# A change to a kernel

A Trainium2 kernel in Tile for eight cores. Each change is traced through the code before it is run; then its result is given, and at the end why.

## The inputs

The reference program's inputs, by name, type and shape, before any split over the cores:

~~~text
x: bfloat16 [8, 512, 32, 32]
L0_conv_Wq: bfloat16 [512, 512]
L0_conv_bq: bfloat16 [512]
L0_conv_Wk: bfloat16 [512, 512]
L0_conv_bk: bfloat16 [512]
L0_conv_Wv: bfloat16 [512, 512]
L0_conv_bv: bfloat16 [512]
L0_conv_Wp: bfloat16 [512, 512]
L0_conv_bp: bfloat16 [512]
L1_conv_g_w: bfloat16 [256, 512]
L1_conv_g_b: bfloat16 [256]
L1_conv_theta_w: bfloat16 [256, 512]
L1_conv_theta_b: bfloat16 [256]
L1_conv_phi_w: bfloat16 [256, 512]
L1_conv_phi_b: bfloat16 [256]
L1_conv_W_w: bfloat16 [512, 256]
L1_conv_W_b: bfloat16 [512]
L1_conv_gamma: bfloat16 [512]
L1_conv_beta: bfloat16 [512]
~~~

## The kernel

This version passes the check below.

~~~python
from contextlib import ExitStack
import concourse.bass as bass
import concourse.tile as tile
from concourse import mybir
from concourse.libnrt import (
    PhysicalAddress,
    get_dma_mask_from_physical,
    logical_to_physical_core_id,
)
from concourse.masks import make_identity
BF = mybir.dt.bfloat16
F32 = mybir.dt.float32
ALU = mybir.AluOpType
ACTF = mybir.ActivationFunctionType
AX = mybir.AxisListType
PE = mybir.EngineType.PE
DVE = mybir.EngineType.DVE
ACT = mybir.EngineType.Activation
POOL = mybir.EngineType.Pool
P = 128
NB = 8
C = 512
N = 1024
HALF = 512
EPS = 1e-5
RZ_LO = 1e-20
RZ_HI = 1e20
M_ALL = NB * N
WARM = 8
def input_shard_spec():
    return {"x": (("core_a", "core_b", "hbm"), None, None, None)}
def kernel(tc, ins, outs):
    nc = tc.nc
    with ExitStack() as ctx:
        _emit(ctx, tc, nc, ins, outs[0])
def _emit(ctx, tc, nc, ins, out):
    cp = ctx.enter_context(tc.tile_pool(name="consts", bufs=1))
    wk = ctx.enter_context(tc.tile_pool(name="work", bufs=2))
    psM = ctx.enter_context(tc.tile_pool(name="psM", bufs=2, space=bass.MemoryType.PSUM))
    psS_ctx = tc.tile_pool(name="psS", bufs=3, space=bass.MemoryType.PSUM)
    psS = psS_ctx.__enter__()
    late_pool = []
    pid = nc.partition_id()
    xin = ins["x"][:].rearrange("b (k p) h w -> p (b k) (h w)", p=P)
    x = cp.tile([P, 4, N], BF, name="x")
    wkT = cp.tile([P, 4, C], BF, name="wkT")
    wqT = cp.tile([P, 4, C], BF, name="wqT")
    wvT = cp.tile([P, 4, C], BF, name="wvT")
    wpT = cp.tile([P, 4, C], BF, name="wpT")
    tpwT = cp.tile([P, 4, C], BF, name="tpwT")
    gwT = cp.tile([P, 4, 256], BF, name="gwT")
    wwT = cp.tile([P, 2, C], BF, name="wwT")
    gwN = cp.tile([P, 2, C], BF, name="gwN")
    def wload(dst, src, lo, hi, base=0):
        nc.sync.dma_start_transpose(out=dst[:, :, base + lo:base + hi], in_=src[lo:hi, :])
    def col(name, key, k, eng):
        t = cp.tile([P, k], BF, name=name + "_b")
        eng.dma_start(out=t[:], in_=ins[key][:].rearrange("(k p) -> p k", p=P))
        return t
    warm = cp.tile([P, HALF], BF, name="warm")
    nc.vector.memset(warm[:], 0.0)
    wload(wkT, ins["L0_conv_Wk"], 0, 128)
    def xload(eng, k, hh):
        eng.dma_start(out=x[:, k:k + 2, hh * HALF:(hh + 1) * HALF], in_=xin[:, k:k + 2, hh * HALF:(hh + 1) * HALF])
    for k, hh in ((0, 0), (2, 0), (0, 1)):
        xload(nc.scalar, k, hh)
    wload(wqT, ins["L0_conv_Wq"], 0, 128)
    xload(nc.sync, 2, 1)
    bv = cp.tile([P, C], BF, name="bv")
    nc.scalar.dma_start(out=bv[:], in_=ins["L0_conv_bv"][:].unsqueeze(0).broadcast_to([P, C]))
    wload(wvT, ins["L0_conv_Wv"], 0, 256)
    wload(wkT, ins["L0_conv_Wk"], 128, 256)
    wload(wqT, ins["L0_conv_Wq"], 128, 256)
    wload(wkT, ins["L0_conv_Wk"], 256, 512)
    wload(wqT, ins["L0_conv_Wq"], 256, 512)
    wload(wvT, ins["L0_conv_Wv"], 256, 512)
    wload(wpT, ins["L0_conv_Wp"], 0, 512)
    wload(tpwT, ins["L1_conv_theta_w"], 0, 256)
    wload(tpwT, ins["L1_conv_phi_w"], 0, 256, base=256)
    wload(gwT, ins["L1_conv_g_w"], 0, 256)
    wload(wwT, ins["L1_conv_W_w"], 0, 512)
    nc.sync.dma_start(out=gwN[:], in_=ins["L1_conv_g_w"][:].rearrange("(k p) c -> p k c", p=P))
    ident = cp.tile([P, P], BF, name="ident")
    make_identity(nc, ident[:])
    bk_b = col("bk", "L0_conv_bk", 4, nc.gpsimd)
    bq_b = col("bq", "L0_conv_bq", 4, nc.gpsimd)
    ones = cp.tile([P, P], BF, name="ones")
    nc.gpsimd.memset(ones[:], 1.0)
    mhalf = cp.tile([P, 1], F32, name="mhalf")
    nc.gpsimd.memset(mhalf[:], -0.5)
    late = [("bp", "L0_conv_bp", 4), ("gb", "L1_conv_g_b", 2), ("wb", "L1_conv_W_b", 4),
            ("gamma", "L1_conv_gamma", 4), ("beta", "L1_conv_beta", 4)]
    late_b = [col(n, k, w, nc.sync) for n, k, w in late]
    tpb = cp.tile([P, C], BF, name="tpb")
    nc.sync.dma_start(out=tpb[:, 0:256], in_=ins["L1_conv_theta_b"][:].unsqueeze(0).broadcast_to([P, 256]))
    nc.sync.dma_start(out=tpb[:, 256:512], in_=ins["L1_conv_phi_b"][:].unsqueeze(0).broadcast_to([P, 256]))
    def cast(name, t):
        f = cp.tile([P, t.shape[1]], F32, name=name)
        nc.vector.tensor_copy(f[:], t[:])
        return f
    K = [cp.tile([P, N], BF, name=f"K{p}") for p in range(4)]
    V = cp.tile([P, 8, 8, 66], BF, name="V")
    nc.gpsimd.memset(V[:, :, :, 64:65], 1.0)
    oT = cp.tile([P, 4, 8, P], BF, name="oT")
    O = [cp.tile([P, 4, HALF], BF, name=f"O{h}") for h in range(2)]
    x1 = [cp.tile([P, 4, HALF], BF, name=f"x1_{h}") for h in range(2)]
    tp = [cp.tile([P, C], BF, name=f"tp{i}") for i in range(8)]
    g = [cp.tile([P, 2, HALF], BF, name=f"g{h}") for h in range(2)]
    rz = cp.tile([P, 8, 8], F32, name="rz")
    z = [cp.tile([P, N], BF, name=f"z{j}") for j in range(4)]
    st = [cp.tile([P, 2, 2], F32, name=f"st{j}") for j in range(4)]
    zall = [cp.tile([P, 7, N], BF, name=f"zall{j}") for j in range(4)]
    stall = [cp.tile([P, 8, 2, 2], F32, name=f"stall{j}") for j in range(4)]
    Q = {}
    E = {}
    AVs = {}
    def mtile():
        return psM.tile([P, 512], F32, name="pm", tag="pm")
    def bank():
        return psS.tile([P, 2, 512], F32, name="s", tag="s")
    turn = [0]
    def tbank():
        turn[0] += 1
        if late_pool and turn[0] % 4:
            return late_pool[0].tile([P, 512], F32, name="t", tag="t", bufs=6)
        return mtile()
    def acc(pm, ops, lo=0, hi=None):
        n = len(ops)
        for k in range(lo, n if hi is None else hi):
            nc.tensor.matmul(pm, lhsT=ops[k][0], rhs=ops[k][1], start=k == 0, stop=k == n - 1)
    def kops(p, h):
        return [(wkT[:, k, p * P:(p + 1) * P], x[:, k, h * HALF:(h + 1) * HALF]) for k in range(4)]
    def e_K(pm, p, h):
        nc.vector.tensor_scalar(out=K[p][:, h * HALF:(h + 1) * HALF], in0=pm,
                                scalar1=bk[:, p:p + 1], scalar2=None, op0=ALU.add)
    def u_K(p, h):
        pm = mtile()
        acc(pm[:], kops(p, h))
        e_K(pm[:], p, h)
    def qops(p, h):
        return [(wqT[:, k, p * P:(p + 1) * P], x[:, k, h * HALF:(h + 1) * HALF]) for k in range(4)]
    def e_Q(pm, p, h):
        Q[(p, h)] = q = wk.tile([P, HALF], BF, name="Q", tag="Q", bufs=3)
        nc.vector.tensor_scalar(out=q[:], in0=pm, scalar1=bq[:, p:p + 1], scalar2=None, op0=ALU.add)
    def u_Q(p, h):
        pm = mtile()
        acc(pm[:], qops(p, h))
        e_Q(pm[:], p, h)
    def vstep(pm, mb, c):
        acc(pm, [(x[:, k, mb * P:(mb + 1) * P], wvT[:, k, c * 256:(c + 1) * 256]) for k in range(4)])
    def e_V(pm, mb, c):
        nc.vector.tensor_tensor(
            out=V[:, mb:mb + 2, 4 * c:4 * c + 4, 0:64], in0=pm.rearrange("p (m h d) -> p m h d", m=2, d=64),
            in1=bv[:, c * 256:(c + 1) * 256].rearrange("p (h d) -> p h d", d=64).unsqueeze(1).broadcast_to([P, 2, 4, 64]),
            op=ALU.add)
    def new_E(p, h):
        E[(p, h)] = wk.tile([P, 8, 2, HALF], BF, name="E", tag="E", bufs=2)
    def qk(p, h, m):
        if m == 0:
            new_E(p, h)
        s = bank()
        q = Q[(p, h)]
        for j in range(2):
            nc.tensor.matmul(s[:, j, :], lhsT=K[p][64 * j:64 * j + 64, m * P:(m + 1) * P],
                             rhs=q[64 * j:64 * j + 64, :], start=True, stop=True)
        return s
    def ex(s, p, h, m):
        nc.scalar.activation(out=E[(p, h)][:, m, :, :], in_=s[:], func=ACTF.Exp, scale=0.125)
    def avv(pm):
        return pm[:, 0:260].rearrange("p (b d) -> p b d", d=65)
    def m_AV(pm, p, h, j, nbs):
        e = E[(p, h)]
        for nb in nbs:
            acc(avv(pm)[:, nb, :], [(e[:, m, j, nb * P:(nb + 1) * P], V[:, m, 2 * p + j, 0:65]) for m in range(8)])
    def e_AV(pm, p, h, j):
        hd = 2 * p + j
        r = rz[:, hd, 4 * h:4 * h + 4]
        nc.vector.reciprocal(out=r, in_=avv(pm)[:, :, 64])
        nc.vector.tensor_tensor(out=oT[:, p, 4 * h:4 * h + 4, j * 64:j * 64 + 64], in0=avv(pm)[:, :, 0:64],
                                in1=r.unsqueeze(2).broadcast_to([P, 4, 64]), op=ALU.mult)
    def u_AV(p, h, j):
        pm = tbank()
        m_AV(pm, p, h, j, range(4))
        e_AV(pm, p, h, j)
    def u_D(p, h):
        nc.sync.dma_start_transpose(out=O[h][:, p, :].rearrange("c (b n) -> c b n", n=P),
                                    in_=oT[:, p, 4 * h:4 * h + 4, :].rearrange("n b c -> n (b c)"))
    def u_T(p, h):
        pm = tbank().bitcast(BF)
        for nb in range(4):
            nc.tensor.transpose(pm[:, nb * P:(nb + 1) * P], oT[:, p, 4 * h + nb, :], ident[:])
        nc.vector.tensor_copy(O[h][:, p, :], pm[:, 0:512])
    def pops(oc, h):
        return [(wpT[:, k, oc * P:(oc + 1) * P], O[h][:, k, :]) for k in range(4)]
    def e_P(pm, oc, h):
        nc.vector.scalar_tensor_tensor(out=x1[h][:, oc, :], in0=pm, scalar=bp[:, oc:oc + 1],
                                       in1=x[:, oc, h * HALF:(h + 1) * HALF], op0=ALU.add, op1=ALU.add)
    def u_P(oc, h):
        pm = tbank()
        acc(pm[:], pops(oc, h))
        e_P(pm[:], oc, h)
    def tops(i):
        h, nb = divmod(i, 4)
        return [(x1[h][:, k, nb * P:(nb + 1) * P], tpwT[:, k, :]) for k in range(4)]
    def e_TP(pm, i):
        nc.vector.tensor_tensor(out=tp[i][:], in0=pm, in1=tpb[:], op=ALU.add)
    def u_TP(i):
        pm = tbank()
        acc(pm[:], tops(i))
        e_TP(pm[:], i)
    def gops(gc, h):
        return [(gwT[:, k, gc * P:(gc + 1) * P], x1[h][:, k, :]) for k in range(4)]
    def e_G(pm, gc, h, act):
        if act:
            nc.scalar.activation(out=g[h][:, gc, :], in_=pm, func=ACTF.Identity, bias=gb[:, gc:gc + 1])
        else:
            nc.vector.tensor_scalar(out=g[h][:, gc, :], in0=pm, scalar1=gb[:, gc:gc + 1], scalar2=None, op0=ALU.add)
    def u_G(gc, h, act=False):
        pm = tbank()
        acc(pm[:], gops(gc, h))
        e_G(pm[:], gc, h, act)
    f = cp.tile([P, 2, 256], BF, name="f")
    okt = cp.tile([P, 64], F32, name="okt")
    cnt = cp.tile([P, 1], F32, name="cnt")
    badp = cp.tile([P, 1], BF, name="badp")
    badc = cp.tile([P, 1], F32, name="badc")
    badall = cp.tile([P, NB], F32, name="badall")
    flag = cp.tile([P, 1], mybir.dt.int32, name="flag")
    a2 = cp.tile([P, 2, C], BF, name="a2")
    A0 = cp.tile([P, 4, P], BF, name="A0")
    wb0 = cp.tile([P, 1], F32, name="wb0")
    def fops(cc):
        return [(tp[i][:, cc * P:(cc + 1) * P], tp[i][:, 256:512]) for i in range(8)]
    def e_f(pm, cc):
        if cc == 0:
            nc.vector.tensor_scalar(out=f[:, cc, :], in0=pm, scalar1=1.0 / N, scalar2=None, op0=ALU.mult)
        else:
            nc.scalar.activation(out=f[:, cc, :], in_=pm, func=ACTF.Copy, scale=1.0 / N)
    def aops(dc, lo, hi):
        return [(f[:, cc, dc * P:(dc + 1) * P], wwT[:, cc, lo:hi]) for cc in range(2)]
    def e_a2(pm, dc, lo, hi):
        if dc == 0:
            nc.vector.tensor_copy(a2[:, dc, lo:hi], pm)
        else:
            nc.scalar.copy(out=a2[:, dc, lo:hi], in_=pm)
    def slow_attention():
        for h in range(2):
            for p in range(4):
                if h == 0:
                    u_K(p, 0)
                    u_K(p, 1)
                u_Q(p, h)
                new_E(p, h)
                q, e = Q[(p, h)], E[(p, h)]
                nc.vector.tensor_scalar(out=q[:], in0=q[:], scalar1=0.125, scalar2=None, op0=ALU.mult)
                for j in range(2):
                    lo, hi = 64 * j, 64 * j + 64
                    for nb in range(4):
                        s = [tbank() for _ in range(2)]
                        nm = wk.tile([P, 2], F32, name="nm", tag="nm")
                        for c in range(2):
                            nc.tensor.matmul(s[c][:], lhsT=q[lo:hi, nb * P:(nb + 1) * P],
                                             rhs=K[p][lo:hi, c * HALF:(c + 1) * HALF], start=True, stop=True)
                            nc.vector.tensor_reduce(out=nm[:, c:c + 1], in_=s[c][:], axis=AX.X, op=ALU.max, negate=True)
                        nc.vector.tensor_tensor(out=nm[:, 0:1], in0=nm[:, 0:1], in1=nm[:, 1:2], op=ALU.min)
                        en = z[nb]
                        for c in range(2):
                            nc.scalar.activation(out=en[:, c * HALF:(c + 1) * HALF], in_=s[c][:], func=ACTF.Exp,
                                                 bias=nm[:, 0:1])
                        pt = tbank().bitcast(BF)
                        for m in range(8):
                            nc.tensor.transpose(pt[:, m * P:(m + 1) * P], en[:, m * P:(m + 1) * P], ident[:])
                        nc.scalar.copy(out=e[:, :, j, nb * P:(nb + 1) * P],
                                       in_=pt[:, 0:1024].rearrange("p (m n) -> p m n", n=P))
                u_AV(p, h, 0)
                u_AV(p, h, 1)
                u_T(p, h)
    def part(opsf, ids, hi):
        pms = []
        for i in ids:
            o = opsf(i)
            pm = tbank()[:, 0:o[0][1].shape[-1]]
            acc(pm, o, 0, hi)
            pms.append(pm)
        return pms
    def rest(opsf, evac, ids, pms, lo):
        for pm, i in zip(pms, ids):
            acc(pm, opsf(i), lo)
            evac(pm, i)
    zpm = []
    def flag_check():
        rzf = rz[:].rearrange("p a b -> p (a b)")
        nc.vector.tensor_scalar(out=okt[:], in0=rzf, scalar1=RZ_LO, scalar2=None, op0=ALU.is_ge)
        nc.vector.scalar_tensor_tensor(out=okt[:], in0=rzf, scalar=RZ_HI, in1=okt[:], op0=ALU.is_le, op1=ALU.mult,
                                       accum_out=cnt[:])
        nc.vector.tensor_scalar(out=badp[:], in0=cnt[:], scalar1=64.0, scalar2=None, op0=ALU.is_lt)
    def flag_sum():
        pm = tbank()
        nc.tensor.matmul(pm[:, 0:1], lhsT=ones[:], rhs=badp[:], start=True, stop=True)
        nc.vector.tensor_copy(badc[:], pm[:, 0:1])
    def tail(first):
        p1, eP1 = (lambda oc: pops(oc, 1)), (lambda pm, oc: e_P(pm, oc, 1))
        if first:
            pa = part(p1, (0, 1), 3)
            u_T(3, 1)
            flag_check()
            pa += part(p1, (2, 3), 3)
            rest(p1, eP1, range(4), pa, 3)
        else:
            for oc in range(4):
                for h in range(2):
                    u_P(oc, h)
            for i in range(4):
                u_TP(i)
        pa = part(tops, (4, 5), 3)
        rest(tops, e_TP, (4, 5), pa, 3)
        u_TP(6)
        u_TP(7)
        if first:
            flag_sum()
        for cc in range(2):
            pm = part(fops, (cc,), 8)[0]
            e_f(pm, cc)
        zpm[:] = [tbank() for _ in range(2)]
        for h in range(2):
            nc.tensor.matmul(zpm[h][:], lhsT=ident[:], rhs=x1[h][:, 0, :], start=True, stop=False)
        for dc in range(2):
            pm = part(lambda d: aops(d, 0, P), (dc,), 2)[0]
            e_a2(pm, dc, 0, P)
        gpm = tbank()
        acc(gpm[:], gops(0, 0), 0, 2)
        for i in range(2):
            pm = tbank()
            for k in range(2):
                acc(pm[:, k * P:(k + 1) * P],
                    [(gwN[:, dc, (2 * i + k) * P:(2 * i + k + 1) * P], a2[:, dc, 0:P]) for dc in range(2)])
            src = pm[:, 0:2 * P].rearrange("p (k c) -> p k c", k=2)
            if i == 0:
                nc.vector.tensor_copy(A0[:, 0:2, :], src)
            else:
                nc.scalar.copy(out=A0[:, 2:4, :], in_=src)
        pm = tbank()
        acc(pm[:, 0:1], [(a2[:, dc, 0:P], late_b[1][:, dc:dc + 1]) for dc in range(2)])
        nc.vector.tensor_tensor(out=wb0[:], in0=pm[:, 0:1], in1=wb[:, 0:1], op=ALU.add)
        acc(gpm[:], gops(0, 0), 2)
        e_G(gpm[:], 0, 0, True)
    def a2_rest():
        for dc in range(2):
            pm = tbank()[:, 0:C - P]
            acc(pm, aops(dc, P, C))
            e_a2(pm, dc, P, C)
    def zstage(js):
        for j in js:
            if j == 1:
                a2_rest()
                u_G(1, 0, act=True)
                u_G(0, 1, act=True)
                u_G(1, 1, act=True)
            if j == 0:
                pms, bias = zpm, wb0[:]
            else:
                pms, bias = [tbank() for _ in range(2)], wb[:, j:j + 1]
                for h in range(2):
                    nc.tensor.matmul(pms[h][:], lhsT=ident[:], rhs=x1[h][:, j, :], start=True, stop=False)
            for h in range(2):
                pm = pms[h][:]
                if j == 0:
                    ops = [(A0[:, k, :], x1[h][:, k, :]) for k in range(4)]
                else:
                    ops = [(a2[:, dc, j * P:(j + 1) * P], g[h][:, dc, :]) for dc in range(2)]
                for i, (l, r) in enumerate(ops):
                    nc.tensor.matmul(pm, lhsT=l, rhs=r, start=False, stop=i == len(ops) - 1)
                zs = z[j][:, h * HALF:(h + 1) * HALF]
                sq = wk.tile([P, HALF], BF, name="sq", tag="sq")
                if j == 0 and h == 1:
                    nc.vector.tensor_scalar(out=zs, in0=pm, scalar1=bias, scalar2=0.0, op0=ALU.add,
                                            op1=ALU.add, accum_out=st[j][:, 0, h:h + 1])
                    nc.vector.scalar_tensor_tensor(out=sq[:], in0=zs, scalar=1.0, in1=zs, op0=ALU.mult, op1=ALU.mult,
                                                   accum_out=st[j][:, 1, h:h + 1])
                else:
                    nc.scalar.activation(out=zs, in_=pm, func=ACTF.Identity, bias=bias,
                                         accum_out=st[j][:, 0, h:h + 1])
                    nc.scalar.activation(out=sq[:], in_=pm, func=ACTF.Square, bias=bias,
                                         accum_out=st[j][:, 1, h:h + 1])
    def split(ops, evac, cost):
        box = []
        def one():
            box.append(mtile())
            acc(box[0][:, 0:ops()[0][1].shape[-1]], ops(), 0, 2)
        def two():
            o = ops()
            pm = box[0][:, 0:o[0][1].shape[-1]]
            acc(pm, o, 2)
            evac(pm)
        return [(cost / 2, one), (cost / 2, two)]
    def av1(p, h, j, last):
        box = []
        def one():
            box.append(mtile())
            m_AV(box[0], p, h, j, (0, 1))
        def two():
            m_AV(box[0], p, h, j, (2, 3))
            e_AV(box[0], p, h, j)
            if last:
                u_D(p, h)
        return [(0.58, one), (0.58, two)]
    def av_(p, h):
        return av1(p, h, 0, False) + av1(p, h, 1, True)
    def Us(ops, evac):
        return split(ops, evac, 1.05)
    def UK_(p, h):
        return Us(lambda: kops(p, h), lambda pm: e_K(pm, p, h))
    def UQ_(p, h):
        return Us(lambda: qops(p, h), lambda pm: e_Q(pm, p, h))
    def UP(oc, h):
        return Us(lambda: pops(oc, h), lambda pm: e_P(pm, oc, h))
    def UTP(i):
        return Us(lambda: tops(i), lambda pm: e_TP(pm, i))
    def UV(mb, c):
        box = []
        def one():
            box.append(mtile())
            vstep(box[0][:, 0:256], mb, c)
        def two():
            vstep(box[0][:, 256:512], mb + 1, c)
            e_V(box[0][:], mb, c)
        return [(0.53, one), (0.53, two)]
    VA = [UV(mb, 0) for mb in (0, 2, 4, 6)]
    VB = [UV(mb, 1) for mb in (0, 2, 4, 6)]
    memo = {}
    def once(fn):
        def get(*a):
            if (fn, a) not in memo:
                memo[(fn, a)] = fn(*a)
            return memo[(fn, a)]
        return get
    av, UK, UQ = once(av_), once(UK_), once(UQ_)
    fill = {
        0: UK(1, 0) + UK(1, 1) + UQ(1, 0) + VA[0] + VA[1] + VA[2] + VA[3],
        1: UK(2, 0) + UK(2, 1) + UQ(2, 0) + VB[0] + av(0, 0),
        2: UK(3, 0) + UK(3, 1) + UQ(3, 0) + VB[1] + VB[2] + av(1, 0),
        3: VB[3] + UQ(0, 1) + av(2, 0),
        4: UQ(1, 1) + av(3, 0) + UQ(2, 1),
        5: UQ(3, 1) + av(0, 1) + UP(0, 0) + UP(1, 0),
        6: UP(2, 0) + UP(3, 0) + av(1, 1) + UTP(0) + UTP(1),
        7: UTP(2) + av(2, 1),
    }
    units = []
    for kk in range(8):
        total = sum(c for c, _ in fill[kk])
        at = 0.0
        for c, u in fill[kk]:
            at += c
            units.append((8 * kk + 8.0 * at / total - 0.01, u))
    units += [(64, lambda: u_TP(3))]
    with tc.manual_schedule(engines={PE, DVE, ACT}):
        wps = bank()
        for i in range(WARM):
            nc.tensor.matmul(wps[:, i % 2, :], lhsT=warm[:, 0:P], rhs=warm[:], start=True, stop=True)
        bk = cast("bk", bk_b)
        bq = cast("bq", bq_b)
        u_K(0, 0)
        u_Q(0, 0)
        u_K(0, 1)
        done = 0
        cast_late = False
        for t0 in range(0, 64, 3):
            ts = [(t // 8 % 4, t // 32, t % 8) for t in range(t0, min(t0 + 3, 64))]
            ss = [qk(*t) for t in ts]
            for s, t in zip(ss, ts):
                ex(s, *t)
            if t0 >= 15 and not cast_late:
                cast_late = True
                bp, gb, wb, gamma, beta = [cast(n, t) for (n, _, _), t in zip(late, late_b)]
                nc.vector.tensor_scalar(out=gamma[:], in0=gamma[:], scalar1=float(M_ALL) ** 0.5, scalar2=None,
                                        op0=ALU.mult)
            while done < len(units) and units[done][0] <= min(t0 + 3, 64):
                units[done][1]()
                done += 1
        psS_ctx.__exit__(None, None, None)
        late_pool.append(ctx.enter_context(tc.tile_pool(name="psT", bufs=1, space=bass.MemoryType.PSUM)))
        u_AV(3, 1, 0)
        u_AV(3, 1, 1)
        tail(True)
        zstage((0, 1, 2, 3))
    gate = cp.tile([P, 3], BF, name="gate")
    nc.gpsimd.tensor_copy(gate[:], O[1][:, 0:3, HALF - 1])
    near = (1, 2, 3)
    engines = {}
    p0 = logical_to_physical_core_id(0, 0)
    for r in range(1, NB):
        engines[r] = get_dma_mask_from_physical(logical_to_physical_core_id(r, 0), p0).bit_count()
    def exchange(first):
        shared = [t[:] for t in zall] + [t[:, 0:7] for t in stall] + ([badall[:]] if first else [])
        with tc.collective(replica_groups=[list(range(NB))], shared_outs=shared, sems=14 if first else 13) as cc:
            s_st, s_a, s_b, s_loc = cc.sems[0:4], cc.sems[4:8], cc.sems[8:12], cc.sems[12]
            if first:
                cc.remote_dma_broadcast_einops(badall[:].unsqueeze(2), badc[:], remote_sem=cc.sems[13],
                                               repeat="R p f -> S p R f")
            for arm in tc.SwitchCoreId([POOL], n=128):
                me = int(arm) % 128
                r = arm.logical % 8
                dst = logical_to_physical_core_id(arm.logical - r, arm.node_id_4)
                pa = PhysicalAddress.from_phys(dst, node_id=arm.node_id_4)
                if r == 0:
                    cc.wait_entry_barrier(synchronizes=shared)
                    continue
                mask = get_dma_mask_from_physical(me, dst)
                to = dict(pid=pa.pnc, routing_id=pa.rid, dma_engine_mask=mask, local_sem=s_loc)
                for j in range(4):
                    cc.remote_dma(stall[j][:, r - 1], st[j][:], remote_sem=s_st[j], **to)
                    cc.remote_dma(zall[j][:, r - 1, :], z[j][:], remote_sem=(s_a if r in near else s_b)[j], **to)
                cc.wait_inc(s_loc, 8 * mask.bit_count(), acquire_for_writing=[t[:] for t in st + z],
                            block_collective=True)
            n_st = sum(engines.values())
            n_a = sum(engines[r] for r in near)
            n_b = n_st - n_a
            if first:
                cc.wait_inc(cc.sems[13], 16, acquire=[badall[:]])
                nc.vector.tensor_reduce(out=flag[:], in_=badall[:], axis=AX.X, op=ALU.max)
            with tc.If(pid == 0):
                ov = out[:].rearrange("b (k p) h w -> k p b (h w)", p=P)
                with tc.manual_schedule(engines={DVE, POOL}):
                    for j in range(4):
                        nc.vector.tensor_copy(stall[j][:, 7], st[j][:])
                        cc.wait_inc(s_st[j], n_st, acquire=[stall[j][:, 0:7]])
                        tot = wk.tile([P, 2], F32, name="tot", tag="tot")
                        nc.vector.tensor_reduce(out=tot[:], in_=stall[j][:].rearrange("p r s h -> p s r h"),
                                                axis=AX.XY, op=ALU.add)
                        var = wk.tile([P, 1], F32, name="var", tag="var")
                        nc.vector.scalar_tensor_tensor(out=var[:], in0=tot[:, 0:1], scalar=1.0 / M_ALL, in1=tot[:, 0:1],
                                                       op0=ALU.mult, op1=ALU.mult)
                        nc.vector.scalar_tensor_tensor(out=var[:], in0=tot[:, 1:2], scalar=M_ALL * EPS, in1=var[:],
                                                       op0=ALU.add, op1=ALU.subtract)
                        rstd = wk.tile([P, 1], F32, name="rstd", tag="rstd")
                        nc.gpsimd.tensor_tensor(out=rstd[:], in0=var[:], in1=mhalf[:], op=ALU.pow)
                        mg = wk.tile([P, 1], F32, name="mg", tag="mg")
                        nc.vector.scalar_tensor_tensor(out=mg[:], in0=tot[:, 0:1], scalar=1.0 / M_ALL,
                                                       in1=gamma[:, j:j + 1], op0=ALU.mult, op1=ALU.mult)
                        sc = wk.tile([P, 2], F32, name="sc", tag="sc")
                        nc.vector.tensor_tensor(out=sc[:, 0:1], in0=rstd[:], in1=gamma[:, j:j + 1], op=ALU.mult)
                        nc.vector.scalar_tensor_tensor(out=sc[:, 1:2], in0=rstd[:], scalar=mg[:],
                                                       in1=beta[:, j:j + 1], op0=ALU.mult, op1=ALU.subtract)
                        for b in range(NB):
                            if b == 1:
                                cc.wait_inc(s_a[j], n_a, acquire=[zall[j][:, 0:3, :]])
                            if b == 4:
                                cc.wait_inc(s_b[j], n_b, acquire=[zall[j][:, 3:7, :]])
                            src = z[j][:] if b == 0 else zall[j][:, b - 1, :]
                            dst = K[j][:] if b == 0 else src
                            w = HALF if j == 0 and b == 0 else N
                            for lo in range(0, N, w):
                                nc.vector.tensor_scalar(out=dst[:, lo:lo + w], in0=src[:, lo:lo + w], scalar1=sc[:, 0:1],
                                                        scalar2=sc[:, 1:2], op0=ALU.mult, op1=ALU.subtract)
                                (nc.sync if first else nc.gpsimd).dma_start(out=ov[j, :, b, lo:lo + w],
                                                                            in_=dst[:, lo:lo + w])
    exchange(True)
    bad = nc.values_load(flag[0:1, 0:1], engines=[PE, DVE, ACT, POOL])
    with tc.If(bad):
        with tc.manual_schedule(engines={PE, DVE, ACT}):
            slow_attention()
            tail(False)
            zstage((0, 1, 2, 3))
        exchange(False)
~~~

## The check

Each version is built for the chip and then run in the instruction-level simulator with its race detector on. The run must end, and the outputs must be finite and agree with the reference within bounds. A version can fail by a data race, a semaphore race, a deadlock, NaN or inf, wrong values, a read of memory that it has not written, or a refusal by the build. The simulator fills memory that was never written with NaN and refuses most reads of bytes that still belong to an earlier tile. Tile gives a tile its slot at its first write; tiles of one tag take their slots in the order in which the code first writes them, while other ready work may be reordered; a deadlock over slots is found when the kernel is built. The race detector takes semaphore waits and drains, with what follows from them, as order. Queue order serves between TensorE's matmuls and transposes, except in the row-tile case below; on another engine it does not order a compute instruction's write after an earlier compute instruction's read, whatever the distance. It also counts as data races, when nothing orders them, two engines on one PSUM bank and 32-partition quadrant, reads included; two matmuls from different row tiles of one tiling mode into one bank and quadrant; and two Pool instructions in which different Q7 cores both read or both write the same 16 partitions, the cores being counted from each operand's start partition. A wait on an engine's compute instruction covers its earlier compute instructions. Most reads of SBUF or PSUM bytes last written under another tensor's name are refused, padding included.

## Change 1, to the kernel above

~~~diff
--- before.py
+++ after.py
@@ -48,7 +48,6 @@
     wvT = cp.tile([P, 4, C], BF, name="wvT")
     wpT = cp.tile([P, 4, C], BF, name="wpT")
     tpwT = cp.tile([P, 4, C], BF, name="tpwT")
-    gwT = cp.tile([P, 4, 256], BF, name="gwT")
     wwT = cp.tile([P, 2, C], BF, name="wwT")
     gwN = cp.tile([P, 2, C], BF, name="gwN")
     def wload(dst, src, lo, hi, base=0):
@@ -77,7 +76,6 @@
     wload(wpT, ins["L0_conv_Wp"], 0, 512)
     wload(tpwT, ins["L1_conv_theta_w"], 0, 256)
     wload(tpwT, ins["L1_conv_phi_w"], 0, 256, base=256)
-    wload(gwT, ins["L1_conv_g_w"], 0, 256)
     wload(wwT, ins["L1_conv_W_w"], 0, 512)
     nc.sync.dma_start(out=gwN[:], in_=ins["L1_conv_g_w"][:].rearrange("(k p) c -> p k c", p=P))
     ident = cp.tile([P, P], BF, name="ident")
@@ -105,12 +103,11 @@
     O = [cp.tile([P, 4, HALF], BF, name=f"O{h}") for h in range(2)]
     x1 = [cp.tile([P, 4, HALF], BF, name=f"x1_{h}") for h in range(2)]
     tp = [cp.tile([P, C], BF, name=f"tp{i}") for i in range(8)]
-    g = [cp.tile([P, 2, HALF], BF, name=f"g{h}") for h in range(2)]
     rz = cp.tile([P, 8, 8], F32, name="rz")
     z = [cp.tile([P, N], BF, name=f"z{j}") for j in range(4)]
-    st = [cp.tile([P, 2, 2], F32, name=f"st{j}") for j in range(4)]
+    st = [cp.tile([P, 12 if j == 0 else 4], F32, name=f"st{j}") for j in range(4)]
     zall = [cp.tile([P, 7, N], BF, name=f"zall{j}") for j in range(4)]
-    stall = [cp.tile([P, 8, 2, 2], F32, name=f"stall{j}") for j in range(4)]
+    stall = [cp.tile([P, 8, 12 if j == 0 else 4], F32, name=f"stall{j}") for j in range(4)]
     Q = {}
     E = {}
     AVs = {}
@@ -118,12 +115,16 @@
         return psM.tile([P, 512], F32, name="pm", tag="pm")
     def bank():
         return psS.tile([P, 2, 512], F32, name="s", tag="s")
-    turn = [0]
-    def tbank():
+    turn, wide = [0], [True]
+    def tbank(seq=None):
+        if not late_pool:
+            return mtile()
         turn[0] += 1
-        if late_pool and turn[0] % 4:
-            return late_pool[0].tile([P, 512], F32, name="t", tag="t", bufs=6)
-        return mtile()
+        seq = seq or ("zt,t,zt,pm" if wide[0] else "t,pm").split(",")
+        tag = seq[turn[0] % len(seq)]
+        if tag == "pm":
+            return mtile()
+        return late_pool[0].tile([P, 512], F32, name=tag, tag=tag, bufs=4 if tag == "zt" else 2)
     def acc(pm, ops, lo=0, hi=None):
         n = len(ops)
         for k in range(lo, n if hi is None else hi):
@@ -208,17 +209,6 @@
         pm = tbank()
         acc(pm[:], tops(i))
         e_TP(pm[:], i)
-    def gops(gc, h):
-        return [(gwT[:, k, gc * P:(gc + 1) * P], x1[h][:, k, :]) for k in range(4)]
-    def e_G(pm, gc, h, act):
-        if act:
-            nc.scalar.activation(out=g[h][:, gc, :], in_=pm, func=ACTF.Identity, bias=gb[:, gc:gc + 1])
-        else:
-            nc.vector.tensor_scalar(out=g[h][:, gc, :], in0=pm, scalar1=gb[:, gc:gc + 1], scalar2=None, op0=ALU.add)
-    def u_G(gc, h, act=False):
-        pm = tbank()
-        acc(pm[:], gops(gc, h))
-        e_G(pm[:], gc, h, act)
     f = cp.tile([P, 2, 256], BF, name="f")
     okt = cp.tile([P, 64], F32, name="okt")
     cnt = cp.tile([P, 1], F32, name="cnt")
@@ -227,8 +217,8 @@
     badall = cp.tile([P, NB], F32, name="badall")
     flag = cp.tile([P, 1], mybir.dt.int32, name="flag")
     a2 = cp.tile([P, 2, C], BF, name="a2")
-    A0 = cp.tile([P, 4, P], BF, name="A0")
-    wb0 = cp.tile([P, 1], F32, name="wb0")
+    A = [cp.tile([P, 4, P], BF, name=f"A{j}") for j in range(4)]
+    wbz = cp.tile([P, 4], F32, name="wbz")
     def fops(cc):
         return [(tp[i][:, cc * P:(cc + 1) * P], tp[i][:, 256:512]) for i in range(8)]
     def e_f(pm, cc):
@@ -287,7 +277,7 @@
         for pm, i in zip(pms, ids):
             acc(pm, opsf(i), lo)
             evac(pm, i)
-    zpm = []
+    zpm = {}
     def flag_check():
         rzf = rz[:].rearrange("p a b -> p (a b)")
         nc.vector.tensor_scalar(out=okt[:], in0=rzf, scalar1=RZ_LO, scalar2=None, op0=ALU.is_ge)
@@ -321,67 +311,66 @@
         for cc in range(2):
             pm = part(fops, (cc,), 8)[0]
             e_f(pm, cc)
-        zpm[:] = [tbank() for _ in range(2)]
+        wide[0] = False
+        ident_z(0)
+        a2_part(0, P)
+        ident_z(1)
+        A_part(0)
+        a2_part(P, 2 * P)
+        z_part(0)
+        A_part(1)
+        a2_part(2 * P, C)
+        z_part(1)
+        A_part(2)
+        ident_z(2)
+        A_part(3)
+        ident_z(3)
+        z_part(2)
+        z_part(3)
+        wide[0] = True
+    def ident_z(j):
+        zpm[j] = [tbank(["zt"]) for _ in range(2)]
         for h in range(2):
-            nc.tensor.matmul(zpm[h][:], lhsT=ident[:], rhs=x1[h][:, 0, :], start=True, stop=False)
+            nc.tensor.matmul(zpm[j][h][:], lhsT=ident[:], rhs=x1[h][:, j, :], start=True, stop=False)
+    def a2_part(lo, hi):
         for dc in range(2):
-            pm = part(lambda d: aops(d, 0, P), (dc,), 2)[0]
-            e_a2(pm, dc, 0, P)
-        gpm = tbank()
-        acc(gpm[:], gops(0, 0), 0, 2)
+            pm = tbank()[:, 0:hi - lo]
+            acc(pm, aops(dc, lo, hi))
+            e_a2(pm, dc, lo, hi)
+    def A_part(j):
+        js = slice(j * P, (j + 1) * P)
         for i in range(2):
             pm = tbank()
             for k in range(2):
                 acc(pm[:, k * P:(k + 1) * P],
-                    [(gwN[:, dc, (2 * i + k) * P:(2 * i + k + 1) * P], a2[:, dc, 0:P]) for dc in range(2)])
+                    [(gwN[:, dc, (2 * i + k) * P:(2 * i + k + 1) * P], a2[:, dc, js]) for dc in range(2)])
             src = pm[:, 0:2 * P].rearrange("p (k c) -> p k c", k=2)
-            if i == 0:
-                nc.vector.tensor_copy(A0[:, 0:2, :], src)
-            else:
-                nc.scalar.copy(out=A0[:, 2:4, :], in_=src)
-        pm = tbank()
-        acc(pm[:, 0:1], [(a2[:, dc, 0:P], late_b[1][:, dc:dc + 1]) for dc in range(2)])
-        nc.vector.tensor_tensor(out=wb0[:], in0=pm[:, 0:1], in1=wb[:, 0:1], op=ALU.add)
-        acc(gpm[:], gops(0, 0), 2)
-        e_G(gpm[:], 0, 0, True)
-    def a2_rest():
-        for dc in range(2):
-            pm = tbank()[:, 0:C - P]
-            acc(pm, aops(dc, P, C))
-            e_a2(pm, dc, P, C)
-    def zstage(js):
-        for j in js:
-            if j == 1:
-                a2_rest()
-                u_G(1, 0, act=True)
-                u_G(0, 1, act=True)
-                u_G(1, 1, act=True)
+            if i == 0 and j < 3:
+                nc.vector.tensor_copy(A[j][:, 0:2, :], src)
+                continue
+            if i == 1:
+                acc(pm[:, 2 * P:2 * P + 1], [(a2[:, dc, js], late_b[1][:, dc:dc + 1]) for dc in range(2)])
+            nc.scalar.copy(out=A[j][:, 2 * i:2 * i + 2, :], in_=src)
+            if i == 1:
+                nc.scalar.activation(out=wbz[:, j:j + 1], in_=pm[:, 2 * P:2 * P + 1], func=ACTF.Identity,
+                                     bias=wb[:, j:j + 1])
+    def z_part(j):
+        bias = wbz[:, j:j + 1]
+        for h in range(2):
+            pm = zpm[j][h][:]
+            for k in range(4):
+                nc.tensor.matmul(pm, lhsT=A[j][:, k, :], rhs=x1[h][:, k, :], start=False, stop=k == 3)
+            zs = z[j][:, h * HALF:(h + 1) * HALF]
             if j == 0:
-                pms, bias = zpm, wb0[:]
-            else:
-                pms, bias = [tbank() for _ in range(2)], wb[:, j:j + 1]
-                for h in range(2):
-                    nc.tensor.matmul(pms[h][:], lhsT=ident[:], rhs=x1[h][:, j, :], start=True, stop=False)
-            for h in range(2):
-                pm = pms[h][:]
-                if j == 0:
-                    ops = [(A0[:, k, :], x1[h][:, k, :]) for k in range(4)]
-                else:
-                    ops = [(a2[:, dc, j * P:(j + 1) * P], g[h][:, dc, :]) for dc in range(2)]
-                for i, (l, r) in enumerate(ops):
-                    nc.tensor.matmul(pm, lhsT=l, rhs=r, start=False, stop=i == len(ops) - 1)
-                zs = z[j][:, h * HALF:(h + 1) * HALF]
-                sq = wk.tile([P, HALF], BF, name="sq", tag="sq")
-                if j == 0 and h == 1:
-                    nc.vector.tensor_scalar(out=zs, in0=pm, scalar1=bias, scalar2=0.0, op0=ALU.add,
-                                            op1=ALU.add, accum_out=st[j][:, 0, h:h + 1])
-                    nc.vector.scalar_tensor_tensor(out=sq[:], in0=zs, scalar=1.0, in1=zs, op0=ALU.mult, op1=ALU.mult,
-                                                   accum_out=st[j][:, 1, h:h + 1])
-                else:
-                    nc.scalar.activation(out=zs, in_=pm, func=ACTF.Identity, bias=bias,
-                                         accum_out=st[j][:, 0, h:h + 1])
-                    nc.scalar.activation(out=sq[:], in_=pm, func=ACTF.Square, bias=bias,
-                                         accum_out=st[j][:, 1, h:h + 1])
+                nc.vector.bn_stats(out=st[0][:, 6 * h:6 * h + 6], in_=pm)
+                nc.scalar.activation(out=zs, in_=pm, func=ACTF.Identity, bias=bias)
+                continue
+            sq = wk.tile([P, HALF], BF, name="sq", tag="sq")
+            nc.scalar.activation(out=zs, in_=pm, func=ACTF.Identity, bias=bias, accum_out=st[j][:, h:h + 1])
+            nc.scalar.activation(out=sq[:], in_=pm, func=ACTF.Square, bias=bias, accum_out=st[j][:, 2 + h:3 + h])
+        if j == 0:
+            means = st[0][:].rearrange("p (g s) -> p g s", s=3)[:, :, 1]
+            nc.vector.tensor_scalar(out=means, in0=means, scalar1=bias, scalar2=None, op0=ALU.add)
     def split(ops, evac, cost):
         box = []
         def one():
@@ -472,7 +461,7 @@
             if t0 >= 15 and not cast_late:
                 cast_late = True
                 bp, gb, wb, gamma, beta = [cast(n, t) for (n, _, _), t in zip(late, late_b)]
-                nc.vector.tensor_scalar(out=gamma[:], in0=gamma[:], scalar1=float(M_ALL) ** 0.5, scalar2=None,
+                nc.vector.tensor_scalar(out=gamma[:, 1:4], in0=gamma[:, 1:4], scalar1=float(M_ALL) ** 0.5, scalar2=None,
                                         op0=ALU.mult)
             while done < len(units) and units[done][0] <= min(t0 + 3, 64):
                 units[done][1]()
@@ -482,7 +471,6 @@
         u_AV(3, 1, 0)
         u_AV(3, 1, 1)
         tail(True)
-        zstage((0, 1, 2, 3))
     gate = cp.tile([P, 3], BF, name="gate")
     nc.gpsimd.tensor_copy(gate[:], O[1][:, 0:3, HALF - 1])
     near = (1, 2, 3)
@@ -523,19 +511,28 @@
                 with tc.manual_schedule(engines={DVE, POOL}):
                     for j in range(4):
                         nc.vector.tensor_copy(stall[j][:, 7], st[j][:])
+                        if j == 0:
+                            m2 = stall[0][:, 7, 2:3]
+                            nc.vector.tensor_scalar(out=m2, in0=m2, scalar1=M_ALL * EPS, scalar2=None, op0=ALU.add)
                         cc.wait_inc(s_st[j], n_st, acquire=[stall[j][:, 0:7]])
                         tot = wk.tile([P, 2], F32, name="tot", tag="tot")
-                        nc.vector.tensor_reduce(out=tot[:], in_=stall[j][:].rearrange("p r s h -> p s r h"),
-                                                axis=AX.XY, op=ALU.add)
-                        var = wk.tile([P, 1], F32, name="var", tag="var")
-                        nc.vector.scalar_tensor_tensor(out=var[:], in0=tot[:, 0:1], scalar=1.0 / M_ALL, in1=tot[:, 0:1],
-                                                       op0=ALU.mult, op1=ALU.mult)
-                        nc.vector.scalar_tensor_tensor(out=var[:], in0=tot[:, 1:2], scalar=M_ALL * EPS, in1=var[:],
-                                                       op0=ALU.add, op1=ALU.subtract)
                         rstd = wk.tile([P, 1], F32, name="rstd", tag="rstd")
-                        nc.gpsimd.tensor_tensor(out=rstd[:], in0=var[:], in1=mhalf[:], op=ALU.pow)
+                        if j == 0:
+                            nc.vector.bn_aggr(out=tot[:], in_=stall[j][:].rearrange("p r s -> p (r s)"))
+                            mean, var = 1.0, tot[:, 1:2]
+                        else:
+                            nc.vector.tensor_reduce(out=tot[:], in_=stall[j][:].rearrange("p r (s h) -> p s r h", h=2),
+                                                    axis=AX.XY, op=ALU.add)
+                            mean = 1.0 / M_ALL
+                            v = wk.tile([P, 1], F32, name="var", tag="var")
+                            nc.vector.scalar_tensor_tensor(out=v[:], in0=tot[:, 0:1], scalar=1.0 / M_ALL,
+                                                           in1=tot[:, 0:1], op0=ALU.mult, op1=ALU.mult)
+                            nc.vector.scalar_tensor_tensor(out=v[:], in0=tot[:, 1:2], scalar=M_ALL * EPS, in1=v[:],
+                                                           op0=ALU.add, op1=ALU.subtract)
+                            var = v[:]
+                        nc.gpsimd.tensor_tensor(out=rstd[:], in0=var, in1=mhalf[:], op=ALU.pow)
                         mg = wk.tile([P, 1], F32, name="mg", tag="mg")
-                        nc.vector.scalar_tensor_tensor(out=mg[:], in0=tot[:, 0:1], scalar=1.0 / M_ALL,
+                        nc.vector.scalar_tensor_tensor(out=mg[:], in0=tot[:, 0:1], scalar=mean,
                                                        in1=gamma[:, j:j + 1], op0=ALU.mult, op1=ALU.mult)
                         sc = wk.tile([P, 2], F32, name="sc", tag="sc")
                         nc.vector.tensor_tensor(out=sc[:, 0:1], in0=rstd[:], in1=gamma[:, j:j + 1], op=ALU.mult)
@@ -560,5 +557,4 @@
         with tc.manual_schedule(engines={PE, DVE, ACT}):
             slow_attention()
             tail(False)
-            zstage((0, 1, 2, 3))
         exchange(False)
~~~

### Trace

**Step 1. Hunks in order.**
- `gwT` and its transposing load go, as do `g`, `gops`, `e_G`, `u_G`, `a2_rest` and `zstage`.
- `st[0]` becomes [P,12], the other `st` become [P,4], and `stall` follows.
- `tbank` gains tags: `zt` with 4 slots, `t` with 2, plus `pm`.
- `A0` becomes four `A[j]`, `wb0` becomes `wbz` [P,4], and `zpm` becomes a dict.
- `tail` now runs `ident_z`, `a2_part`, `A_part` and `z_part`.
- The scale on `gamma` covers columns 1:4 only.
- The exchange uses `bn_aggr` for j = 0.
- Both `zstage` calls are removed.

**Step 2. Space.** PSUM: `psT` now holds 4 + 2 = 6 banks and `psM` 2, which is 8 of 8, once `psS` (3 × 2 banks) has exited. SBUF: `gwT` frees 2 KiB and `g` 4 KiB per partition. `A` adds 3 KiB, and `stall[0]` and `st[0]` a few hundred bytes. SBUF use shrinks.

**Step 3. Leftover names.** Does anything still call a removed helper? `zstage` is gone at both call sites, and `fill` uses `UP`, `UTP`, `av`, `UK`, `UQ` and `VA`/`VB` only. `gb` is still cast but never read, which is harmless. `late_b[1]` is the bf16 `gb` column loaded by `col`, so the bias matmul has a written operand. `ident_z` and its companions are defined after `tail` but before it is called.

**Step 4. Slots in the first tail.** Can a tag be asked for while all its holders are still needed later? Before `late_pool` is filled, `tbank` returns `mtile()` without counting; `u_TP(3)` is emitted there, at t0 = 63. Then:
- Turn 1, `u_AV(3,1,0)`: `t`. Turn 2, `u_AV(3,1,1)`: `zt`.
- Turns 3 and 4, `part(p1,(0,1),3)`: `pm`, `zt`, both held.
- Turn 5, `u_T(3,1)`: `t`, evacuated at once.
- Turns 6 and 7, `part(p1,(2,3),3)`: `zt`, `pm`.

Two `pm`, two `zt` and no `t` are held, within 2, 4 and 2. `rest` frees them in order. Turns 8 and 9 are `zt`, `t`; turns 10 and 11 are `zt`, `pm`; `flag_sum` is `zt`; the two `fops` tiles are `t`, `zt`. Every one is evacuated before the next group needs its slot.

**Step 5. Slots in the z part.** `ident_z(0)` takes two `zt` and `ident_z(1)` two more, so all four are held. `wide[0] = False` sends `a2_part` and `A_part` to `t,pm`, each tile evacuated inside its own call. `ident_z(2)` needs the slots of `zpm[0]`, and `z_part(0)` stands before it. `ident_z(3)` needs those of `zpm[1]`, and `z_part(1)` stands before it. Program order on PE, DVE and ACT is therefore itself an order that can run. Could it jam on re-entry? `wide[0] = True` at the end restores the start state. `slow_attention` holds at most two `s` and one `pt`; any three neighbours of `zt,t,zt,pm` fit.

**Step 6. Written bits.** Does a later `start=True` damage an open group? The ident matmuls open `zpm[j][h]` with `start=True, stop=False`, each in its own bank. The Trainium skill's PSUM page confines the clear to the output's 2 KiB bank and written quadrants, and `t`/`pm` tiles lie in other banks. In `A_part`, three groups share one bank at columns 0:128, 128:256 and 256:257, each finished before the next starts; the clear leaves data, and nothing accumulates afterwards. The closing matmuls in `z_part` have `start=False` for all four k, adding onto the residual.

**Step 7. Two engines on one bank.** In `z_part(0)`, `nc.vector.bn_stats(... in_=pm)` and `nc.scalar.activation(out=zs, in_=pm ...)` read the same bank on DVE and ACT. With no wait between them this would be a collision. They go through Tile on one tile, whose bank tracking serializes same-bank pairs of two engines, reads included. In `A_part`, copy and bias read are both ACT, after PE has finished.

**Step 8. Operands.** `bn_stats` takes one PSUM input of 512 fp32 and writes 6 fp32 to SBUF. `wbz[:, j:j+1]` is written by ACT in `A_part(j)`, before `z_part(j)` in every case: 0, 1, 2, then 3 before `z_part(3)`. ACT reads it as bias and DVE as `scalar1`; Tile supplies the waits. The Pool `pow` now reads `tot[:,1:2]`, which is SBUF fp32, written by `bn_aggr`.

**Step 9. Statistics for j = 0.** The Trainium skill does not say how `bn_stats` lays out its six values. The code takes two triples per half: count, mean, and count times variance. Under that reading, `means` picks columns 1, 4, 7 and 10, and adding the bias shifts the means only, leaving spread unchanged. The count over cores is 8 × 4 × 256 = 8192 = `M_ALL`. Adding `M_ALL * EPS` to one triple's third value (`2:3` of row 7) then gives variance + EPS after `bn_aggr`. `mean = 1.0` and unscaled `gamma[:,0]` match. If the third value were a plain variance, adding 0.08192 to it would be weighted wrongly; the chosen constant fits only the product form, so this remains the one unseen convention.

**Step 10. Statistics for j > 0.** Columns 0 and 1 hold sums, 2 and 3 squares; `"p r (s h) -> p s r h"` with h = 2 reduces to the pair. The variance expression is M(var + EPS), and `gamma[:,1:4]` carries √M. Consistent.

**Step 11. Algebra.** `A[j]` is g_wᵀ·a2 for output block j, and `wbz` adds a2ᵀ·g_b to `wb`. x1 + Aᵀx1 + `wbz` equals the former a2ᵀ(g_w x1 + g_b) + `wb` + x1. Only the bf16 rounding point moves, as block 0 already had it.

**Step 12. Exchange.** `stall[j][:, r - 1]` and `st[j][:]` match at 12 or 4 columns. The number of remote DMAs stays 8 per core, so `8 * mask.bit_count()` and `n_st` hold. Row 7 is local: copy, then the EPS add, then `bn_aggr` after `wait_inc` acquires rows 0:7. On the second exchange the copy refreshes row 7, so EPS is not added twice. `st` and `z` rewrites follow `acquire_for_writing`. Tag `var` is now first written at j = 1, and `tot` of j = 0 is last read by Pool and DVE well before j = 2 needs its slot.

**Step 13. Weighing.** No certain fault was found. The riskiest new access is the DVE and ACT read pair on `zpm[0]`, closed by Tile's same-bank ordering on that tile. The slot cycle is closed by `z_part(0)` and `z_part(1)` standing before `ident_z(2)` and `ident_z(3)`. The remaining doubt is the `bn_stats` layout, which would show as wrong values. The forecast is a pass.

Verdict before the run: it passes the check (chance of passing: 83 in 100).

### Result

The version passed the check.

## Why change 1 passed

A near version deadlocked:

~~~text
concourse.bass_interp.DeadlockException: Deadlock detected!
Tile pm_1421 (needed by I-1422, InstMatmult from kernel.py::127) is waiting for a slot of tag 'pm' (without tag= or offset=, a tile's tag is its name) of pool 'psM' (bufs=2); all of that tag's slots are held by pm_1390, pm_1402.
If the tiles on a line above must be live at the same time, raise bufs= for their tag or give some of them another tag.
Core 0, ins I-1423, InstMatmult from kernel.py::127 deadlocked waiting for instruction I-1422, InstMatmult from kernel.py::127 to start in instruction I-1423
[cut]
~~~

From that version to this one:

~~~diff
--- before.py
+++ after.py
@@ -116,10 +116,14 @@
     def bank():
         return psS.tile([P, 2, 512], F32, name="s", tag="s")
-    turn = [0]
-    def tbank():
+    turn, wide = [0], [True]
+    def tbank(seq=None):
+        if not late_pool:
+            return mtile()
         turn[0] += 1
-        if late_pool and turn[0] % 4:
-            return late_pool[0].tile([P, 512], F32, name="t", tag="t", bufs=6)
-        return mtile()
+        seq = seq or ("zt,t,zt,pm" if wide[0] else "t,pm").split(",")
+        tag = seq[turn[0] % len(seq)]
+        if tag == "pm":
+            return mtile()
+        return late_pool[0].tile([P, 512], F32, name=tag, tag=tag, bufs=4 if tag == "zt" else 2)
     def acc(pm, ops, lo=0, hi=None):
         n = len(ops)
@@ -308,4 +312,5 @@
             pm = part(fops, (cc,), 8)[0]
             e_f(pm, cc)
+        wide[0] = False
         ident_z(0)
         a2_part(0, P)
@@ -323,6 +328,7 @@
         z_part(2)
         z_part(3)
+        wide[0] = True
     def ident_z(j):
-        zpm[j] = [tbank() for _ in range(2)]
+        zpm[j] = [tbank(["zt"]) for _ in range(2)]
         for h in range(2):
             nc.tensor.matmul(zpm[j][h][:], lhsT=ident[:], rhs=x1[h][:, j, :], start=True, stop=False)
~~~

The place most easily broken is PSUM slots in `tail`: `zpm[0]` and `zpm[1]` stay open across `a2_part` and `A_part`, until `z_part(0)` and `z_part(1)`. `tbank(["zt"])` puts all four on a tag with `bufs=4`, and `wide[0] = False` keeps the short-lived tiles on `t,pm`, each evacuated inside its own call. `ident_z(2)` follows `z_part(0)`, and `ident_z(3)` follows `z_part(1)`.

In the near version every fourth turn took `pm`. Counted by hand, `u_TP(3)` is turn 1, `ident_z(0)` takes 16 and 17, and `ident_z(1)` takes 20 and 21. Turns 16 and 20 are both `pm`, so `zpm[0][0]` and `zpm[1][0]` fill its two slots. Turn 24, the first tile of `a2_part(P, 2 * P)`, is `pm` again, but `z_part(0)` stands after it. The message fits: `pm_1421` waits while `pm_1390` and `pm_1402` hold the tag. The message names no caller, but its numbers agree. Giving one number to each tile and each instruction from `pm_1390` as `zpm[0][0]` makes `zpm[1][0]` 1402, the first tile of `a2_part(P, 2 * P)` 1421 and its first matmul 1422. Line 127 is the matmul inside `acc`, which `a2_part` calls and `ident_z` does not.

The slot rule, a slot given at first write in code order, is the check's; it decides together with `tc.manual_schedule(engines={PE, DVE, ACT})`, which keeps `z_part(0)`'s matmuls behind the waiting one on PE. By the check such a deadlock is found when the kernel is built, so nothing of the near version reached a chip. The kernel before change 1 kept one `zpm` pair open here, and `gpm` beside it until the end of `tail`.

The trace in hindsight. Steps 4 and 5 decided it: the slot walk through turn 14 recounts correctly, and the four `zt` holders meet `bufs=4`.

Step 12 is false where it says "The number of remote DMAs stays 8 per core": the arm with `r == 0` sends none, and each of the other seven cores sends 8. The waits are unaffected.

Step 9 rested on a guess about the `bn_stats` layout. The pass settles that, in the simulator, the product reading gives values within bounds. Step 7's shared read of `zpm[0]` by DVE and ACT raised no race there either; nothing was run on a chip.

To carry over. When a change holds PSUM accumulators open across calls that draw from a rotating allocator, count the turns to see which tag each held tile gets, and check that no tag whose slots are all held is asked for again before the call that frees one of them.
